# A change to a kernel

A Trainium2 kernel in raw Bass for eight cores. Each change is traced through the code before it is run; then its result is given, and at the end why.

## The inputs

The reference program's inputs, by name, type and shape, before any split over the cores:

~~~text
L0_attn_x: float32 [16, 256, 128]
L0_attn_in_proj_w: float32 [512, 128]
L0_attn_conv_w: float32 [256, 1, 4]
L0_attn_conv_b: float32 [256]
L0_attn_x_proj_w: float32 [40, 256]
L0_attn_dt_proj_w: float32 [256, 8]
L0_attn_dt_proj_b: float32 [256]
L0_attn_A_log: float32 [256, 16]
L0_attn_D: float32 [256]
L0_attn_out_proj_w: float32 [128, 256]
L0_attn_ln1_g: float32 [128]
L0_attn_ln1_b: float32 [128]
L0_attn_ln2_g: float32 [128]
L0_attn_ln2_b: float32 [128]
L0_attn_ffn_w1: float32 [512, 128]
L0_attn_ffn_b1: float32 [512]
L0_attn_ffn_w2: float32 [128, 512]
L0_attn_ffn_b2: float32 [128]
L0_ffn_Wg: float32 [8, 128, 512]
L0_ffn_Wu: float32 [8, 128, 512]
L0_ffn_Wd: float32 [8, 512, 128]
~~~

## The kernel

This version passes the check below. Parts that the changes do not touch are left out, as marked.

~~~python
from contextlib import ExitStack
import concourse.bass as bass
from concourse import mybir
F32 = mybir.dt.float32
F32R = mybir.dt.float32r
ALU = mybir.AluOpType
ACT = mybir.ActivationFunctionType
CORES = 8
P = 128
EPS = 1e-5
DMA = 16
TAPS = 4
NS = 16
# ... lines 14 to 32 left out
ACT_AT = {"split_hi 5": 2.5, "split_hi 6": 3, "split_down 0": 8.36, "split_down 1": 9, "split_hi 7": 9.39,
# ... lines 34 to 36 left out
POOL_AT = {"rsqrt 1 0": -0.89, "rsqrt 2 0": 4.11, "first 0": 5.5, "second 0": 7.25, "first 1": 9.11,
           "second 1": 11, "first 2": 14.5, "second 2": 15.74, "split_lo 5": 15.74, "first 3": 15.74,
           "split_lo 6": 15.74, "split_lo 7": 15.74, "split_down 0": 15.741, "residuals": 15.742,
           "rsqrt 1 1": 15.743, "split_down 1": 15.75, "split_down 2": 15.753, "split_down 3": 15.9,
           "split_down 4": 15.91, "rsqrt 2 1": 15.99, "split_down 5": 15.99, "split_down 6": 15.99,
           "split_down 7": 15.99}
def placed(table, start, end):
# ... lines 44 to 50 stand in the diff
    DI = win.shape[1] // 2
    NT = DI // P
    WIDE = NT * L
    FT = FF // P
    PAIRS = NE * FT // 2
# ... lines 56 to 61 stand in the diff
    NR = NS // 4
    TOTAL = NCH * NS
    SPLITS = range(PAIRS - 2, NCH * PAIRS - 2)
    assert DM == P and NT == 2 and NCH == 2 and NJ == 2 and WIDE == 512
    with ExitStack() as ctx:
        def sb(name, shape, dt=F32):
            return ctx.enter_context(nc.sbuf_tensor(name, shape, dt))
        def bank(name):
            return ctx.enter_context(nc.psum_tensor(name, [P, 512], F32))
        def sem(name):
            return ctx.enter_context(nc.semaphore(name))
        par = sb("par", [P, PACKED])
        a_neg = sb("a_neg", [P, NT, NS])
# ... lines 75 to 83 stand in the diff
        b2_rows = sb("b2_rows", [P, DM])
        w_stage = sb("w_stage", [P, STAGE_RING, 2, FF])
        w_hi = sb("w_hi", [P, NE, 2, FF], F32R)
        w_lo = sb("w_lo", [P, NE, 2, FF], F32R)
        w_down = sb("w_down", [P, NE, FF])
        ident = sb("ident", [P, P])
        ident_r = sb("ident_r", [P, P], F32R)
        diag_d = sb("diag_d", [P, NT, P])
        idle = sb("idle", [P, 256], mybir.dt.bfloat16)
        pick = sb("pick", [XP, BC])
        pick_r = sb("pick_r", [XP, BC], F32R)
        minus_half = sb("minus_half", [P, NJ])
        xf = sb("xf", [P, NCH, NJ, DM])
        xb = sb("xb", [P, NCH, NJ, DM])
        xn = sb("xn", [P, NCH, NJ, DM])
        xnT = sb("xnT", [P, NCH, TAPS - 1 + L])
        xc = sb("xc", [P, NCH, WIDE])
        sz = sb("sz", [P, NCH, WIDE])
# ... lines 102 to 108 stand in the diff
            dA = scans_only.enter_context(nc.sbuf_tensor("dA", [P, DA_RING, NT, L], F32))
            w = scans_only.enter_context(nc.sbuf_tensor("w", [P, W_RING, WIDE], F32))
        wd_hi = sb("wd_hi", [P, NE, FF], F32R)
        wd_lo = sb("wd_lo", [P, NE, FF], F32R)
        hm_hi = sb("hm_hi", [P, 2, 2 * L], F32R)
        hm_lo = sb("hm_lo", [P, 2, 2 * L], F32R)
# ... lines 115 to 121 stand in the diff
        hT = sb("hT", [P, L])
        fh = wconv
        x_hi = sb("x_hi", [P, NCH, L], F32R)
        x_lo = sb("x_lo", [P, NCH, L], F32R)
# ... lines 126 to 129 left out
        stats = sb("stats", [P, 4, NCH, NJ, 6])
        mv = sb("mv", [P, 4, NCH, NJ, 2])
        ve = sb("ve", [P, 4, NCH, NJ])
        rstd = sb("rstd", [P, 4, NCH, NJ])
        ps_g = [bank("ps_g0"), bank("ps_g1")]
        ps_u = [bank("ps_u0"), bank("ps_u1")]
        ps_m = bank("ps_m")
        ps_b = bank("ps_b")
        ps_c = bank("ps_c")
# ... lines 139 to 146 stand in the diff
        bc_stored, stored = sem("bc_stored"), sem("stored")
        b_loaded = [sem(f"b_loaded{r}") for r in range(B_RING)]
# ... lines 149 to 156 stand in the diff
        ln_rstd = [sem(f"ln_rstd{k}") for k in range(4)]
        ln_done = [sem(f"ln_done{k}") for k in range(4)]
        turned = [sem(f"turned{k}") for k in range(4)]
        xnT_ready, conv_done, z_done, xc_ready, sz_ready = (
            sem("xnT_ready"), sem("conv_done"), sem("z_done"), sem("xc_ready"), sem("sz_ready"))
        xproj_done, bc_hi, bc_ready, dt_done = sem("xproj_done"), sem("bc_hi"), sem("bc_ready"), sem("dt_done")
        dt_ready, u_ready = sem("dt_ready"), sem("u_ready")
        b_spread, b_copied, bc_rows, c_spread = sem("b_spread"), sem("b_copied"), sem("bc_rows"), sem("c_spread")
        w_first, dA_ready, w_ready, scanned, read_out, y_summed, dx_added, first_added, second_added, quad_added = (
            sem("w_first"), sem("dA_ready"), sem("w_ready"), sem("scanned"), sem("read_out"), sem("y_summed"), sem("dx_added"),
            sem("first_added"), [sem("second_added_pool"), sem("second_added_dve")], sem("quad_added"))
        y2_ready, out_done, x1_ready, xs_ready, hT_ready, xs1_ready = (
            sem("y2_ready"), sem("out_done"), sem("x1_ready"), sem("xs_ready"), sem("hT_ready"), sem("xs1_ready"))
        ffn1_done, fh_ready, ffn2_done, x2_ready = sem("ffn1_done"), sem("fh_ready"), sem("ffn2_done"), sem("x2_ready")
        x_hi_ready, x_lo_ready = sem("x_hi_ready"), sem("x_lo_ready")
        gates_full, ups_full, silu_ready, hm_ready, hm_hi_ready, hm_lo_ready, down_done = (
            sem("gates_full"), sem("ups_full"), sem("silu_ready"), sem("hm_ready"), sem("hm_hi_ready"),
            sem("hm_lo_ready"), sem("down_done"))
        yT_ready, res_ready = sem("yT_ready"), sem("res_ready")
        def col(name, k=0):
            return par[:, PACK[name][0] + k:PACK[name][0] + k + 1]
        def tile(t):
            return slice(t * L, (t + 1) * L)
        def blk(j):
            return slice(j * P, (j + 1) * P)
        def split_turn(e):
            return (e - SPLITS.start // 2) % NE
        def slot(c, n):
            return hc[:, (n + c * (n // 4)) % HC_RING, :]
        def since(eng, s, value):
            if value > 0:
                eng.wait_ge(s, value)
        def twice(a):
            return a.unsqueeze(1).to_broadcast([P, NT, L])
        def both(a):
            return a.rearrange("p (t l) -> p t l", t=NT)
        block = ctx.enter_context(nc.Block())
# ... lines 194 to 200 stand in the diff
                sp.dma_start(slot[:, 0, :], wg[e, :, :]).then_inc(done, DMA)
                sp.dma_start(slot[:, 1, :], wu[e, :, :]).then_inc(done, DMA)
            def load_down(e):
                sp.dma_start(w_down[:, e, :].rearrange("p (k d) -> p k d", d=DM),
                             wd[e, :, :].rearrange("(k p) d -> p k d", p=P)).then_inc(wd_loaded[e], DMA)
            def store_bc(c):
                sp.wait_ge(bc_rows, c + 1)
                sp.dma_start(bc_dram[c, :, :], bc_raw[:, :]).then_inc(bc_stored, DMA)
                sp.wait_ge(bc_stored, DMA * (c + 1))
            def load_b(c, q):
                g = c * NQ + q
                since(sp, w_ready, 2 * (g - B_RING) + 1)
                sp.dma_start(b_rep[:, g % B_RING, :].rearrange("p (i l) -> p i l", i=2),
                             bc_dram[c, 2 * q:2 * q + 2, :].unsqueeze(0).to_broadcast([P, 2, L])
                             ).then_inc(b_loaded[g % B_RING], DMA)
            def load_c(q):
                since(sp, read_out, NS + 2 * (q - C_RING + 1) if q >= C_RING else 0)
                sp.dma_start(c_rep[:, q % C_RING, :].rearrange("p (i l) -> p i l", i=2),
                             bc_dram[1, NS + 2 * q:NS + 2 * q + 2, :].unsqueeze(0).to_broadcast([P, 2, L])
                             ).then_inc(c_loaded[q % C_RING], DMA)
# ... lines 221 to 244 stand in the diff
            for q in range(NQ):
                load_b(1, q)
                load_c(q)
                if q == NQ - 3:
                    load_expert(6)
                    load_expert(7)
            for c in range(NCH):
                store(c)
            sp.wait_ge(stored, DMA * NCH)
        @block.tensor
        def _(pe):
            mm = nc.tensor.matmul
            def turn(k, c, dst, src):
                for j in range(NJ):
                    last = nc.tensor.transpose(dst[:, blk(j)], src[:, blk(j)], ident[:, :])
                last.then_inc(turned[k], 1)
            def wake(times, dst):
                pe.wait_ge(zeroed, 1)
                for _ in range(times):
                    mm(dst[:, 0:256], idle[:, 0:P], idle[:, :], start=True, stop=True)
            def turn1(c):
                pe.wait_ge(ln_done[0], c + 1)
                pe.wait_ge(ident_made, 1)
                turn(0, c, ps_g[c], xn[:, c, :, :].rearrange("p j d -> p (j d)"))
            def conv(c, t):
                if t == 0:
                    pe.wait_ge(xnT_ready, c + 1)
                since(pe, xc_ready, NT * (c - 1) + t + 1)
                for k in range(TAPS):
                    pe.wait_ge(wconv_made, k + 1)
                    last = mm(ps_u[t][:, 0:L], wconv[:, k, blk(t)], xnT[:, c, k:k + L],
                              start=(k == 0), stop=(k == TAPS - 1))
# ... lines 277 to 283 stand in the diff
                last.then_inc(z_done, 1)
# ... lines 285 to 302 stand in the diff
                              start=True, stop=True)
                last.then_inc(s, 1)
            def spread_b():
                pe.wait_ge(bc_ready, 1)
                spread(ps_b, 0, 0, b_spread)
# ... lines 308 to 314 stand in the diff
                if q == 0:
                    pe.wait_ge(dt_ready, NT)
                    pe.wait_ge(diag_made, NT)
                    for t in range(NT):
                        mm(ps_y[:, tile(t)], diag_d[:, t, :], xc[:, 0, tile(t)], start=(t == 0), stop=False)
                for n in (2 * q, 2 * q + 1):
                    pe.wait_ge(read_out, n + 1)
                    mm(ps_y[:, :], ident[:, :], slot(0, n), start=False, stop=n == NS - 1).then_inc(y_summed, 1)
            def sum_quad(r):
# ... lines 324 to 326 left out
                mm(ps_y[:, :], ident[:, :], slot(1, 4 * r), start=(r == 0), stop=(r == NR - 1)).then_inc(y_summed, 1)
            def add_in(a, dst):
                for j in range(NJ):
                    mm(dst[:, blk(j)], ident[:, :], a[:, j, :], start=(j == 0), stop=False)
            def out_proj(c, dst):
# ... lines 332 to 334 left out
                pe.wait_ge(tailw_loaded, 3 * DMA)
                for j in range(NJ):
                    for t in range(NT):
                        last = mm(dst[:, blk(j)], y2[:, t * L + j * P:t * L + (j + 1) * P], wout_sb[:, t, :],
                                  start=(c == 1 and j == 0 and t == 0), stop=(j == NJ - 1 and t == NT - 1))
                last.then_inc(out_done, 1)
            def turn23(k, c, dst):
                pe.wait_ge(ln_done[k], c + 1)
                turn(k, c, dst, xn[:, c, :, :].rearrange("p j d -> p (j d)"))
            def ffn1(c, f, dst):
                if f == 0:
                    pe.wait_ge(hT_ready, c + 1)
                mm(dst[:, 0:L], w1_sb[:, blk(f)], hT[:, :], start=True, stop=True).then_inc(ffn1_done, 1)
            def ffn2(c, f, dst):
                pe.wait_ge(fh_ready, FFT * c + f + 1)
                for j in range(NJ):
                    last = mm(dst[:, blk(j)], fh[:, f, blk(j)], w2_sb[:, f, :], start=(c == 1 and f == 0 and j == 0),
                              stop=(f == FFT - 1 and j == NJ - 1))
                if f == FFT - 1:
                    last.then_inc(ffn2_done, 1)
# ... lines 355 to 361 stand in the diff
                for part, dst, s in ((0, ps_g[p % 2], gates_full), (1, ps_u[p % 2], ups_full)):
                    for i in range(2):
                        f = blk(2 * half + i)
                        mm(dst[:, tile(i)], w_lo[:, e, part, f], x_hi[:, c, :], start=True, stop=False)
                        mm(dst[:, tile(i)], w_hi[:, e, part, f], x_hi[:, c, :], start=False, stop=False)
                        if p == 0 and part == 0 and i == 0:
                            pe.wait_ge(x_lo_ready, c + 1)
                        last = mm(dst[:, tile(i)], w_hi[:, e, part, f], x_lo[:, c, :], start=False, stop=True)
                    last.then_inc(s, 1)
            def down(c, p):
                g, (e, half) = c * PAIRS + p, divmod(p, 2)
                acc = ps_m[:, 0:L]
                if p == 0:
                    if c == 0:
                        pe.wait_ge(bc_ready, NCH)
# ... lines 377 to 387 left out
                for i in range(2):
                    f, t, stop = blk(2 * half + i), tile(i), g in (PAIRS - 1, SPLITS.stop - 1) and i == 1
                    if split:
                        mm(acc, wd_hi[:, e, f], hm_hi[:, p % 2, t], start=False, stop=False)
                        mm(acc, wd_hi[:, e, f], hm_lo[:, p % 2, t], start=False, stop=False)
                        last = mm(acc, wd_lo[:, e, f], hm_hi[:, p % 2, t], start=False, stop=stop)
                    else:
                        last = mm(acc, w_down[:, e, f], hm[:, p % 2, t], start=False, stop=stop)
                last.then_inc(down_done, 1)
            def down_turned(p, dst):
# ... lines 398 to 400 left out
                e, half = divmod(p, 2)
                pe.wait_ge(wd_loaded[e], DMA)
                for i in range(2):
                    for j in range(NJ):
                        last = mm(dst[:, blk(j)], hm[:, p % 2, i * L + j * P:i * L + (j + 1) * P],
                                  w_down[:, e, blk(2 * half + i)], start=(p == PAIRS - 2 and i == 0 and j == 0),
                                  stop=(p == PAIRS - 1 and i == 1 and j == NJ - 1))
                last.then_inc(down_done, 1)
            def add_turned(dst):
                pe.wait_ge(yT_ready, NCH)
                for j in range(NJ):
                    mm(dst[:, blk(j)], yT[:, blk(j)], ident[:, :], start=False, stop=False)
            def turn4(c, dst):
                pe.wait_ge(yT_ready, c + 1)
                turn(3, c, dst, yT)
# ... lines 416 to 428 stand in the diff
            z(0)
            z(1)
            spread_c(1)
            for q in range(NQ):
                sum_y(q)
                if q + 2 < NQ:
                    spread_c(q + 2)
# ... lines 436 to 442 stand in the diff
            pe.wait_ge(dt_ready, NT * NCH)
            turn23(1, 0, ps_u[0])
            pe.wait_ge(xs_ready, 1)
            add_in(xs[:, 0, :].rearrange("p (j d) -> p j d", d=DM), ps_g[0])
            wake(3, ps_m)
            for f, dst in enumerate((ps_g[1], ps_u[1], ps_m)):
                ffn1(0, f, dst)
# ... lines 450 to 453 left out
            wake(20, ps_m)
            turn23(2, 0, ps_g[1])
            wake(7, ps_m)
# ... lines 457 to 482 left out
        def _(act):
            fn = nc.scalar.activation
            def evac1(c):
                act.wait_ge(turned[0], c + 1)
                act.wait_ge(par_loaded, DMA)
                fn(xnT[:, c, TAPS - 1:], ps_g[c][:, 0:L], ACT.Identity, scale=col("g1"), bias=col("b1")).then_inc(xnT_ready, 1)
            def silu_x(c, t):
                act.wait_ge(conv_done, NT * c + t + 1)
                fn(xc[:, c, tile(t)], ps_u[t][:, 0:L], ACT.Silu, bias=col("conv_b", t)).then_inc(xc_ready, 1)
            def silu_z(c):
                act.wait_ge(z_done, c + 1)
                fn(sz[:, c, :], ps_g[c][:, :], ACT.Silu).then_inc(sz_ready, 1)
            def softplus(c):
                nc.scalar.preload_act_table_set("softplus")
                act.wait_ge(dt_done, c + 1)
                for t in range(NT):
                    fn(dt[:, c, tile(t)], ps_dt[c][:, tile(t)], ACT.Softplus, bias=col("dt_b", t)).then_inc(dt_ready, 1)
                nc.scalar.preload_act_table_set("exp_and_others")
            def exps(c, n):
                g = c * NS + n
# ... lines 503 to 521 stand in the diff
            def relu(c, f, src):
                act.wait_ge(ffn1_done, FFT * c + f + 1)
                since(act, ffn2_done, c)
                fn(fh[:, f, :], src[:, 0:L], ACT.Relu, bias=col("ffn_b1", f)).then_inc(fh_ready, 1)
            def split_x(c, src):
                act.wait_ge(turned[2], c + 1)
# ... lines 528 to 534 stand in the diff
                act.wait_ge(wd_loaded[e], DMA)
                fn(wd_hi[:, e, :], w_down[:, e, :], ACT.Copy).then_inc(wd_hi_made, 1)
            def silu(c, p):
                g = c * PAIRS + p
                act.wait_ge(gates_full, g + 1)
                since(act, hm_ready, g - 1)
                fn(sg[:, p % 2, :], ps_g[p % 2][:, :], ACT.Silu).then_inc(silu_ready, 1)
            def hm_high(g):
                act.wait_ge(hm_ready, g + 1)
                if g - 2 in SPLITS:
                    act.wait_ge(down_done, g - 1)
                    act.wait_ge(hm_lo_ready, g - 1 - SPLITS.start)
                fn(hm_hi[:, g % 2, :], hm[:, g % 2, :], ACT.Copy).then_inc(hm_hi_ready, 1)
            def take_sum(c):
# ... lines 549 to 570 stand in the diff
                        silu_x(1, t)
# ... lines 572 to 579 stand in the diff
            for n in range(NS):
                exps(1, n)
            nc.scalar.preload_act_table_set("silu_and_others")
            for g in range(NCH * PAIRS):
# ... lines 584 to 587 left out
                for name, numbers in placed(ACT_AT, g, g + 1):
                    if name == "split_hi":
                        split_hi(*numbers)
# ... lines 591 to 602 left out
        def _(dve):
            tt, ts, stt = nc.vector.tensor_tensor, nc.vector.tensor_scalar, nc.vector.scalar_tensor_tensor
            def ln_stats(k, c, src):
                for j in range(NJ):
                    last = nc.vector.bn_stats(stats[:, k, c, j, :], src[:, blk(j)])
                last.then_inc(ln_steps[k], 1)
                dve.wait_ge(ln_steps[k], 2 * c + 1)
                for j in range(NJ):
                    last = nc.vector.bn_aggr(mv[:, k, c, j, :], stats[:, k, c, j, :])
                last.then_inc(ln_steps[k], 1)
                dve.wait_ge(ln_steps[k], 2 * c + 2)
                ts(ve[:, k, c, :], mv[:, k, c, :, 1], EPS, None, ALU.add).then_inc(ln_var[k], 1)
            def ln_norm(k, c, dst, src):
                dve.wait_ge(ln_rstd[k], c + 1)
                for j in range(NJ):
                    last = ts(dst[:, j, :], src[:, blk(j)], mv[:, k, c, j, 0:1], rstd[:, k, c, j:j + 1],
                              ALU.subtract, ALU.mult)
                return last
# ... lines 621 to 625 left out
            def evac1(c):
                dve.wait_ge(turned[0], c + 1)
                dve.wait_ge(par_loaded, DMA)
                ts(xnT[:, c, TAPS - 1:], ps_g[c][:, 0:L], col("g1"), col("b1"), ALU.mult, ALU.add).then_inc(xnT_ready, 1)
            def norm1_end(c):
# ... lines 631 to 656 stand in the diff
                dve.wait_ge(dA_ready, g + 1)
                dve.wait_ge(*((w_ready, g) if g else (w_first, 1)))
                since(dve, read_out, g - H_RING + 1)
                nc.vector.tensor_tensor_scan(h[:, g % H_RING, :], dA[:, g % DA_RING, :, :].rearrange("p t l -> p (t l)"),
                                             w[:, g % W_RING, :], 0.0, ALU.mult, ALU.add).then_inc(scanned, 1)
            def read(c, n):
# ... lines 663 to 682 left out
                tt(both(slot(c, n)), both(h[:, g % H_RING, :]), twice(c_pair[:, tile(n % 2)]), ALU.mult).then_inc(read_out, 1)
# ... lines 684 to 689 left out
            def add_quad(r):
                dve.wait_ge(first_added, r + 1)
                if r == NR - 1:
                    dve.wait_ge(read_out, TOTAL)
                    tt(slot(1, 4 * r + 2), slot(1, 4 * r + 2), slot(1, 4 * r + 3), ALU.add).then_inc(second_added[1], 1)
# ... lines 695 to 697 left out
                tt(slot(1, 4 * r), slot(1, 4 * r), slot(1, 4 * r + 2), ALU.add).then_inc(quad_added, 1)
            def gate(c):
# ... lines 700 to 702 left out
                if c:
                    for t in range(NT):
                        stt(y2[:, tile(t)], xc[:, c, tile(t)], col("D", t), ps_y[:, tile(t)], ALU.mult, ALU.add).then_inc(dx_added, 1)
                    dve.wait_ge(dx_added, NT)
                tt(y2[:, :], y2[:, :] if c else ps_y[:, :], sz[:, c, :], ALU.mult).then_inc(y2_ready, 1)
            def norm2(c, src):
                dve.wait_ge(out_done, c + 1)
                if c:
                    tt(x1[:, :], flat(c), src[:, 0:L], ALU.add).then_inc(x1_ready, 1)
# ... lines 712 to 717 left out
            def residuals(src):
                dve.wait_ge(xb_ready, 1)
                tt(xs[:, 0, :], xb[:, 0, :, :].rearrange("p j d -> p (j d)"), src[:, 0:L], ALU.add).then_inc(xs_ready, 1)
            def norm3(c, src):
                dve.wait_ge(ffn2_done, c + 1)
                if c:
                    dve.wait_ge(xs1_ready, 1)
                    tt(x1[:, :], xs[:, c, :], src[:, 0:L], ALU.add).then_inc(x2_ready, 1)
# ... lines 726 to 731 left out
            def evac2(c, src):
                dve.wait_ge(turned[1], c + 1)
                ts(hT[:, :], src[:, 0:L], col("g2"), col("b2"), ALU.mult, ALU.add).then_inc(hT_ready, 1)
            def relu(c, f, src):
                dve.wait_ge(ffn1_done, FFT * c + f + 1)
# ... lines 737 to 743 stand in the diff
            def split_x(c, src):
                dve.wait_ge(x_hi_ready, c + 1)
                tt(x_lo[:, c, :], src[:, 0:L], x_hi[:, c, :].bitcast(F32), ALU.subtract).then_inc(x_lo_ready, 1)
            def times(c, p):
# ... lines 748 to 752 left out
                else:
                    since(dve, down_done, g - 1)
                tt(hm[:, p % 2, :], sg[:, p % 2, :], ps_u[p % 2][:, :], ALU.mult).then_inc(hm_ready, 1)
            def hm_low(g):
# ... lines 757 to 759 left out
                tt(hm_lo[:, g % 2, :], hm[:, g % 2, :], hm_hi[:, g % 2, :].bitcast(F32), ALU.subtract).then_inc(hm_lo_ready, 1)
            def norm4(c, src):
                if c == 0:
                    dve.wait_ge(turned[3], 1)
                else:
                    dve.wait_ge(down_done, NCH * PAIRS)
                ln_stats(3, c, src[:, 0:L])
# ... lines 767 to 796 stand in the diff
                for name, numbers in placed(DVE_AT, start, end):
                    if name == "scan":
                        scan(1, *numbers)
                    if name == "read":
# ... lines 801 to 805 left out
                    if name == "norm2":
                        norm2(1, ps_b)
# ... lines 808 to 838 left out
            for g in range(NCH * PAIRS):
# ... lines 840 to 844 left out
            norm4(1, ps_b)
            norm4_end(1, ps_b)
        @block.gpsimd
        def _(pool):
            tt = nc.gpsimd.tensor_tensor
# ... lines 850 to 855 stand in the diff
                q = c * NQ + n // 2
                if q == 0:
                    pool.wait_ge(b_copied, 1)
                else:
                    pool.wait_ge(b_loaded[q % B_RING], DMA * (q // B_RING + (q % B_RING > 0)))
                since(pool, scanned, g - W_RING + 1)
                tt(both(w[:, g % W_RING, :]), both(u[:, c, :]), twice(b_rep[:, q % B_RING, tile(n % 2)]),
                   ALU.mult).then_inc(w_ready, 1)
            def add(r, first, s):
                n = 4 * r + first
                pool.wait_ge(read_out, NS + n + 2)
                tt(slot(1, n), slot(1, n), slot(1, n + 1), ALU.add).then_inc(s, 1)
            def add_bias():
                pool.wait_ge(b2_loaded, DMA)
                for c in range(NCH):
                    pool.wait_ge(x_loaded[c], DMA)
                    tt(xb[:, c, :, :], xf[:, c, :, :], b2_rows[:, :].unsqueeze(1).to_broadcast([P, NJ, DM]),
                       ALU.add).then_inc(xb_ready, 1)
            def residuals():
                pool.wait_ge(xb_ready, NCH)
# ... lines 876 to 882 stand in the diff
                e = (SPLITS.start // 2 + k) % NE
                pool.wait_ge(wd_hi_made, k + 1)
                tt(wd_lo[:, e, :], w_down[:, e, :], wd_hi[:, e, :].bitcast(F32), ALU.subtract).then_inc(wd_lo_made, 1)
            nc.gpsimd.memset(minus_half[:, :], -0.5).then_inc(consts_made, 1)
            nc.gpsimd.memset(ident[:, :], 0.0).then_inc(pick_steps, 1)
# ... lines 888 to 890 left out
            nc.gpsimd.affine_select(out=ident[:, :], in_=ident[:, :], compare_op=ALU.not_equal, fill=1.0,
                                    base=0, pattern=[[-1, P]], channel_multiplier=1).then_inc(ident_made, 1)
            rsqrt(0, 0)
            for part in range(2):
                nc.gpsimd.affine_select(out=pick[:, :], in_=pick[:, :], compare_op=ALU.not_equal, fill=1.0,
                                        base=-part * LO, pattern=[[-1, BC]], channel_multiplier=1).then_inc(pick_steps, 1)
                pool.wait_ge(pick_steps, 3 + part)
            pool.wait_ge(ident_made, 1)
# ... lines 899 to 909 stand in the diff
                if n >= 0:
                    dbx(1, n)
                for name, numbers in placed(POOL_AT, n, n + 1):
# ... lines 913 to 918 left out
                    if name == "split_lo":
                        split_lo(*numbers)
# ... lines 921 to 926 left out
def kernel(L0_attn_x, L0_attn_in_proj_w, L0_attn_conv_w, L0_attn_conv_b, L0_attn_x_proj_w, L0_attn_dt_proj_w,
# ... lines 928 to 930 left out
    import numpy as np
    import concourse.bacc as bacc
    from concourse.bass_utils import run_bass_kernel_spmd
    def channels(a, tail=1):
        a = np.asarray(a).reshape(-1, P, tail)
        return a.transpose(1, 0, 2).reshape(P, -1)
    parts = {
        "g1": channels(L0_attn_ln1_g), "b1": channels(L0_attn_ln1_b),
        "g2": channels(L0_attn_ln2_g), "b2": channels(L0_attn_ln2_b),
        "conv_b": channels(L0_attn_conv_b), "dt_b": channels(L0_attn_dt_proj_b), "D": channels(L0_attn_D),
        "ffn_b1": channels(L0_attn_ffn_b1), "A_log": channels(L0_attn_A_log, NS),
    }
# ... lines 943 to 958 stand in the diff
        "ffn_b2": np.broadcast_to(np.asarray(L0_attn_ffn_b2), (P, P)),
        "wg": np.asarray(L0_ffn_Wg), "wu": np.asarray(L0_ffn_Wu), "wd": np.asarray(L0_ffn_Wd),
    }
    shared = {k: np.ascontiguousarray(v) for k, v in shared.items()}
    x = np.asarray(L0_attn_x)
    per = x.shape[0] // CORES
    in_maps = [{"x": np.ascontiguousarray(x[i * per:(i + 1) * per]), **shared} for i in range(CORES)]
    nc = bacc.Bacc("TRN2", target_bir_lowering=False, num_devices=1, dynamic_dma_scratch_size=1024)
    args = {k: nc.dram_tensor(k, v.shape, mybir.dt.from_np(v.dtype), kind="ExternalInput").ap()
            for k, v in in_maps[0].items()}
    out = nc.dram_tensor("out", in_maps[0]["x"].shape, F32, kind="ExternalOutput").ap()
    bc_dram = nc.dram_tensor("bc_dram", (per, 2 * NS, x.shape[1]), F32).ap()
    build(nc, **args, bc_dram=bc_dram, out=out)
    r = run_bass_kernel_spmd(nc, in_maps, core_ids=list(range(CORES)))
    return np.concatenate([r.results[i]["out"] for i in range(CORES)], axis=0)
~~~

## The check

Each version is built for the chip and then run in the instruction-level simulator with its race detector on. The run must end, and the outputs must be finite and agree with the reference within bounds. A version can fail by a data race, a semaphore race, a deadlock, NaN or inf, wrong values, a read of memory that it has not written, or a refusal by the build. The simulator fills memory that was never written with NaN and refuses most reads of bytes that still belong to an earlier tile. The race detector takes semaphore waits and drains, with what follows from them, as order. Queue order serves between TensorE's matmuls and transposes, except in the row-tile case below; on another engine it does not order a compute instruction's write after an earlier compute instruction's read, whatever the distance. It also counts as data races, when nothing orders them, two engines on one PSUM bank and 32-partition quadrant, reads included; two matmuls from different row tiles of one tiling mode into one bank and quadrant; and two Pool instructions in which different Q7 cores both read or both write the same 16 partitions, the cores being counted from each operand's start partition. A wait on an engine's compute instruction covers its earlier compute instructions. Most reads of SBUF or PSUM bytes last written under another tensor's name are refused, padding included.

## Change 1, to the kernel above

~~~diff
--- before.py
+++ after.py
@@ -44,7 +44,7 @@
     for key in sorted((k for k, at in table.items() if start <= at < end), key=table.get):
         name, *numbers = key.split()
         yield name, [int(n) for n in numbers]
-def build(nc, x, packed, conv_rows, win, xproj, dtproj, wout, w1, w2, ffn_b2, wg, wu, wd, bc_dram, out):
+def build(nc, x, packed, conv_rows, win, xproj, rank_w, wout, w1, w2, ffn_b2, wg, wu, wd, bc_dram, out):
     NCH, L, DM = x.shape
     NE, _, FF = wg.shape
     NJ = L // P
@@ -56,6 +56,7 @@
     FFT = w1.shape[1] // P
     BC = 2 * NS
     XP = xproj.shape[1]
+    RANK = rank_w.shape[0]
     LO = 64
     DA_RING, W_RING, H_RING, HC_RING, STAGE_RING, B_RING, C_RING = 14, 6, 3, 4, 3, 4, 4
     NQ = NS // 2
@@ -75,9 +76,9 @@
         win_sb = sb("win_sb", [P, 2 * DI])
         wconv = sb("wconv", [P, TAPS, DI])
         xproj_sb = sb("xproj_sb", [P, NT, XP])
-        dtw = sb("dtw", [XP, DI])
-        dtw_hi = sb("dtw_hi", [XP, DI], F32R)
-        dtw_lo = sb("dtw_lo", [XP, DI], F32R)
+        ones = sb("ones", [1, P])
+        wdt = sb("wdt", [P, NT, DI])
+        bc_raw = sb("bc_raw", [BC, L])
         wout_sb = sb("wout_sb", [P, NT, DM])
         w1_sb = sb("w1_sb", [P, FFT * P])
         w2_sb = sb("w2_sb", [P, FFT, DM])
@@ -102,7 +103,6 @@
         bc = sb("bc", [XP, NCH, L], F32R)
         dt = sb("dt", [P, NCH, WIDE])
         u = sb("u", [P, NCH, WIDE])
-        bc_raw = dtw[0:BC, :]
         b_rep = sb("b_rep", [P, B_RING, 2 * L])
         c_rep = sb("c_rep", [P, C_RING, 2 * L])
         with ExitStack() as scans_only:
@@ -115,7 +115,8 @@
         assert 2 * NE * FF + 4 * 2 * L == (DA_RING + W_RING) * WIDE
         h = sb("h", [P, H_RING, WIDE])
         hc = sb("hc", [P, HC_RING, WIDE])
-        conv_sb = hc[:, 0:2, :].rearrange("p a b -> p (a b)")
+        conv_row = hc[0:1, 0:2, :].rearrange("p a b -> p (a b)")
+        rank_sb = hc[0:RANK, 2, :]
         y2 = win_sb
         x1 = sb("x1", [P, L])
         xs = dt[:, :, 0:L]
@@ -139,8 +140,8 @@
         ps_y = bank("ps_y")
         ps_cs = [ps_c, ps_b]
         ps_dt = [ps_y, ps_u[0]]
-        par_loaded, conv_loaded, win_loaded = sem("par_loaded"), sem("conv_loaded"), sem("win_loaded")
-        xproj_loaded, dtw_loaded, tailw_loaded, b2_loaded, xb_ready = sem("xproj_loaded"), sem("dtw_loaded"), sem("tailw_loaded"), sem("b2_loaded"), sem("xb_ready")
+        par_loaded, conv_loaded, win_loaded, winz_loaded = sem("par_loaded"), sem("conv_loaded"), sem("win_loaded"), sem("winz_loaded")
+        xproj_loaded, rank_loaded, tailw_loaded, b2_loaded, xb_ready = sem("xproj_loaded"), sem("rank_loaded"), sem("tailw_loaded"), sem("b2_loaded"), sem("xb_ready")
         x_loaded = [sem(f"x_loaded{c}") for c in range(NCH)]
         stage_loaded = [sem(f"stage_loaded{r}") for r in range(STAGE_RING)]
         wd_loaded = [sem(f"wd_loaded{e}") for e in range(NE)]
@@ -149,8 +150,8 @@
         c_loaded = [sem(f"c_loaded{r}") for r in range(C_RING)]
         zeroed, ident_made, consts_made, pick_steps = sem("zeroed"), sem("ident_made"), sem("consts_made"), sem("pick_steps")
         a_exp, a_made, diag_made = sem("a_exp"), sem("a_made"), sem("diag_made")
-        wconv_made, dtw_split = sem("wconv_made"), sem("dtw_split")
-        w_hi_made, w_lo_made = sem("w_hi_made"), sem("w_lo_made")
+        taps_spread, wconv_made, wdt_done, wdt_ready = sem("taps_spread"), sem("wconv_made"), sem("wdt_done"), sem("wdt_ready")
+        w_hi_made, w_lo_made = [sem(f"w_hi_made{e}") for e in range(NE)], sem("w_lo_made")
         wd_hi_made, wd_lo_made = sem("wd_hi_made"), sem("wd_lo_made")
         ln_steps = [sem(f"ln_steps{k}") for k in range(4)]
         ln_var = [sem(f"ln_var{k}") for k in range(4)]
@@ -194,7 +195,8 @@
         @block.sync
         def _(sp):
             def load_expert(e):
-                since(sp, w_hi_made, e - STAGE_RING + 1)
+                if e >= STAGE_RING:
+                    sp.wait_ge(w_hi_made[e - STAGE_RING], 1)
                 since(sp, w_lo_made, e - STAGE_RING + 1)
                 slot = w_stage[:, e % STAGE_RING, :, :]
                 done = stage_loaded[e % STAGE_RING]
@@ -221,24 +223,25 @@
             def store(c):
                 sp.wait_ge(res_ready, c + 1)
                 sp.dma_start(out[c, :, :].rearrange("(j p) d -> p j d", p=P), res[:, c, :, :]).then_inc(stored, DMA)
-            for c in range(NCH):
+            def load_x(c):
                 sp.dma_start(xf[:, c, :, :], x[c, :, :].rearrange("(j p) d -> p j d", p=P)).then_inc(x_loaded[c], DMA)
-                if c == 0:
-                    sp.dma_start(win_sb[:, :], win).then_inc(win_loaded, DMA)
+            load_x(0)
+            sp.dma_start(win_sb[:, 0:DI], win[:, 0:DI]).then_inc(win_loaded, DMA)
+            load_x(1)
             sp.dma_start(xproj_sb[:, :, :], xproj.rearrange("(t p) n -> p t n", p=P)).then_inc(xproj_loaded, DMA)
-            sp.dma_start(dtw[:, :], dtproj).then_inc(dtw_loaded, DMA)
+            sp.dma_start(win_sb[:, DI:2 * DI], win[:, DI:2 * DI]).then_inc(winz_loaded, DMA)
             for e in range(STAGE_RING):
                 load_expert(e)
             store_bc(0)
             for q in range(1, B_RING):
                 load_b(0, q)
-            for e in range(STAGE_RING, 6):
-                load_expert(e)
             sp.dma_start(wout_sb[:, :, :], wout.rearrange("(t p) n -> p t n", p=P)).then_inc(tailw_loaded, DMA)
             sp.dma_start(w1_sb[:, :], w1).then_inc(tailw_loaded, DMA)
             sp.dma_start(w2_sb[:, :, :], w2.rearrange("(k p) n -> p k n", p=P)).then_inc(tailw_loaded, DMA)
             for q in range(B_RING, NQ):
                 load_b(0, q)
+            for e in range(STAGE_RING, 6):
+                load_expert(e)
             for e in range(NE):
                 load_down(e)
             store_bc(1)
@@ -277,7 +280,7 @@
                 last.then_inc(conv_done, 1)
             def z(c):
                 pe.wait_ge(xnT_ready, c + 1)
-                pe.wait_ge(win_loaded, DMA)
+                pe.wait_ge(winz_loaded, DMA)
                 for t in range(NT):
                     last = mm(ps_g[c][:, tile(t)], win_sb[:, DI + t * P:DI + (t + 1) * P],
                               xnT[:, c, TAPS - 1:], start=True, stop=True)
@@ -285,18 +288,30 @@
             def x_proj(c):
                 pe.wait_ge(xc_ready, NT * (c + 1))
                 pe.wait_ge(xproj_loaded, DMA)
-                since(pe, bc_ready, c)
+                pe.wait_ge(wdt_ready, 1)
+                since(pe, bc_rows, c)
                 for t in range(NT):
                     last = mm(ps_m[0:XP, 0:L], xproj_sb[:, t, :], xc[:, c, tile(t)], start=(t == 0), stop=(t == NT - 1))
                 last.then_inc(xproj_done, 1)
-            def dt_proj(c):
-                pe.wait_ge(bc_ready, c + 1)
-                pe.wait_ge(dtw_split, 2)
-                since(pe, xc_ready, NT * NCH * c)
+            def spread_taps():
+                pe.wait_ge(zeroed, 2)
+                pe.wait_ge(conv_loaded, DMA)
+                for i, dst in enumerate((ps_b, ps_c)):
+                    mm(dst[:, :], ones[:, :], conv_row[:, i * WIDE:(i + 1) * WIDE], start=True, stop=True).then_inc(taps_spread, 1)
+            def fold_dt():
+                pe.wait_ge(rank_loaded, DMA)
                 for t in range(NT):
-                    mm(ps_dt[c][:, tile(t)], dtw_hi[:, blk(t)], bc[:, c, :], start=True, stop=False)
-                    last = mm(ps_dt[c][:, tile(t)], dtw_lo[:, blk(t)], bc[:, c, :], start=False, stop=True)
-                last.then_inc(dt_done, 1)
+                    last = mm(ps_m[:, tile(t)], rank_sb[:, blk(t)], rank_sb[:, DI:2 * DI], start=True, stop=True)
+                last.then_inc(wdt_done, 1)
+            def dt_proj(c, k):
+                pe.wait_ge(xc_ready, NT * c + k + 1)
+                if k == 0:
+                    pe.wait_ge(wdt_ready, 1)
+                for t in range(NT):
+                    last = mm(ps_dt[c][:, tile(t)], wdt[:, k, blk(t)], xc[:, c, tile(k)], start=(k == 0 and t == 0),
+                              stop=(k == NT - 1 and t == NT - 1))
+                if k == NT - 1:
+                    last.then_inc(dt_done, 1)
             def spread(dst, c, n0, s):
                 for i in range(2):
                     last = mm(dst[:, tile(i)], pick_r[:, n0 + i:n0 + i + 1].to_broadcast([XP, P]), bc[:, c, :],
@@ -308,7 +323,7 @@
             def spread_c(q):
                 pe.wait_ge(bc_ready, 1)
                 if q == 1:
-                    pe.wait_ge(w_first, 1)
+                    pe.wait_ge(b_copied, 1)
                 since(pe, read_out, 2 * (q - 1))
                 spread(ps_cs[q % 2], 0, NS + 2 * q, c_spread)
             def sum_y(q):
@@ -355,7 +370,7 @@
             def up(c, p):
                 g, (e, half) = c * PAIRS + p, divmod(p, 2)
                 pe.wait_ge(w_lo_made, e + 1)
-                pe.wait_ge(w_hi_made, e + 1)
+                pe.wait_ge(w_hi_made[e], 1)
                 if p == 0:
                     pe.wait_ge(x_hi_ready, c + 1)
                 since(pe, hm_ready, g - 1)
@@ -416,13 +431,17 @@
             def front(c):
                 for t in range(NT):
                     conv(c, t)
-            wake(22, ps_b)
+            wake(12, ps_y)
+            spread_taps()
+            fold_dt()
+            wake(4, ps_y)
             turn1(0)
-            wake(6, ps_b)
+            wake(3, ps_y)
             front(0)
+            dt_proj(0, 0)
             turn1(1)
+            dt_proj(0, 1)
             x_proj(0)
-            dt_proj(0)
             spread_b()
             spread_c(0)
             front(1)
@@ -436,7 +455,8 @@
                 if q == 2:
                     x_proj(1)
                 if q == 3:
-                    dt_proj(1)
+                    for k in range(NT):
+                        dt_proj(1, k)
             out_proj(0, ps_g[0])
             pe.wait_ge(bc_rows, NCH)
             wake(24, ps_m)
@@ -503,19 +523,21 @@
                 act.wait_ge(dt_ready, NT * (c + 1))
                 if n == 0 and c == 0:
                     act.wait_ge(a_made, 1)
-                    act.wait_ge(zeroed, 3)
+                    act.wait_ge(zeroed, 4)
                 since(act, scanned, g - DA_RING + 1)
                 for t in range(NT):
                     last = fn(dA[:, g % DA_RING, t, 1:L], dt[:, c, t * L + 1:(t + 1) * L], ACT.Exp,
                               scale=a_neg[:, t, n:n + 1])
                 last.then_inc(dA_ready, 1)
             def copy_b():
-                act.wait_ge(b_spread, 1)
+                act.wait_ge(w_first, 1)
                 fn(b_rep[:, 0, L:2 * L], ps_b[:, L:2 * L], ACT.Copy).then_inc(b_copied, 1)
-            def take_bc(c):
-                act.wait_ge(bc_ready, c + 1)
-                since(act, bc_stored, DMA * c)
-                fn(bc_raw[:, :], ps_m[0:BC, 0:L], ACT.Copy).then_inc(bc_rows, 1)
+            def take_wdt():
+                act.wait_ge(wdt_done, 1)
+                fn(wdt[:, :, :].rearrange("p t n -> p (t n)"), ps_m[:, :], ACT.Copy).then_inc(wdt_ready, 1)
+            def diag(t):
+                act.wait_ge(ident_made, 1)
+                fn(diag_d[:, t, :], ident[:, :], ACT.Copy, scale=col("D", t)).then_inc(diag_made, 1)
             def evac2(c, src):
                 act.wait_ge(turned[1], c + 1)
                 fn(hT[:, :], src[:, 0:L], ACT.Identity, scale=col("g2"), bias=col("b2")).then_inc(hT_ready, 1)
@@ -528,7 +550,7 @@
                 fn(x_hi[:, c, :], src[:, 0:L], ACT.Copy).then_inc(x_hi_ready, 1)
             def split_hi(e):
                 act.wait_ge(stage_loaded[e % STAGE_RING], 2 * DMA * (e // STAGE_RING + 1))
-                fn(w_hi[:, e, :, :], w_stage[:, e % STAGE_RING, :, :], ACT.Copy).then_inc(w_hi_made, 1)
+                fn(w_hi[:, e, :, :], w_stage[:, e % STAGE_RING, :, :], ACT.Copy).then_inc(w_hi_made[e], 1)
             def split_down(k):
                 e = (SPLITS.start // 2 + k) % NE
                 act.wait_ge(scanned, TOTAL)
@@ -549,22 +571,28 @@
                 act.wait_ge(down_done, (PAIRS, SPLITS.stop)[c])
                 since(act, turned[3], c)
                 fn(yT[:, :], ps_m[:, 0:L], ACT.Copy).then_inc(yT_ready, 1)
+            act.dma_start(conv_row[:, :], conv_rows).then_inc(conv_loaded, DMA)
             act.dma_start(par[:, :], packed).then_inc(par_loaded, DMA)
-            act.dma_start(conv_sb, conv_rows).then_inc(conv_loaded, DMA)
+            act.dma_start(rank_sb[:, :], rank_w).then_inc(rank_loaded, DMA)
             act.dma_start(b2_rows[:, :], ffn_b2).then_inc(b2_loaded, DMA)
             nc.scalar.preload_act_table_set("exp_and_others")
             act.wait_ge(par_loaded, DMA)
             lo, hi = PACK["A_log"]
             fn(a_neg[:, :, :].rearrange("p t n -> p (t n)"), par[:, lo:hi], ACT.Exp).then_inc(a_exp, 1)
             nc.scalar.preload_act_table_set("silu_and_others")
+            take_wdt()
             evac1(0)
             for t in range(NT):
+                diag(t)
+            for t in range(NT):
                 silu_x(0, t)
-            take_bc(0)
             softplus(0)
-            copy_b()
             for n in range(NS):
                 exps(0, n)
+                if n == 0:
+                    copy_b()
+                if n == 5:
+                    split_hi(2)
                 if n == 9:
                     nc.scalar.preload_act_table_set("silu_and_others")
                     for t in range(NT):
@@ -572,8 +600,6 @@
                     silu_z(0)
                     silu_z(1)
                     nc.scalar.preload_act_table_set("exp_and_others")
-                if n == 12:
-                    take_bc(1)
             softplus(1)
             for e in range(3, 5):
                 split_hi(e)
@@ -631,26 +657,22 @@
                 ln_norm(0, c, xn[:, c, :, :], flat(c)).then_inc(ln_done[0], 1)
             def scale_taps():
                 dve.wait_ge(win_loaded, DMA)
-                dve.wait_ge(conv_loaded, DMA)
                 for k in range(TAPS):
-                    tt(wconv[:, k, :], win_sb[:, 0:DI], conv_sb[:, k * DI:(k + 1) * DI], ALU.mult).then_inc(wconv_made, 1)
-            def split_dtw():
-                dve.wait_ge(dtw_loaded, DMA)
-                nc.vector.tensor_copy(dtw_hi[:, :], dtw[:, :]).then_inc(dtw_split, 1)
-                dve.wait_ge(dtw_split, 1)
-                tt(dtw_lo[:, :], dtw[:, :], dtw_hi[:, :].bitcast(F32), ALU.subtract).then_inc(dtw_split, 1)
+                    dve.wait_ge(taps_spread, k // 2 + 1)
+                    tt(wconv[:, k, :], win_sb[:, 0:DI], (ps_b, ps_c)[k // 2][:, tile(k % 2)], ALU.mult).then_inc(wconv_made, 1)
             def split_bc(c):
                 dve.wait_ge(xproj_done, c + 1)
                 nc.vector.tensor_copy(bc[:, c, :], ps_m[0:XP, 0:L]).then_inc(bc_hi, 1)
                 dve.wait_ge(bc_hi, c + 1)
                 tt(bc[LO:XP, c, :], ps_m[LO:XP, 0:L], bc[LO:XP, c, :].bitcast(F32), ALU.subtract).then_inc(bc_ready, 1)
+                since(dve, bc_stored, DMA * c)
+                nc.vector.tensor_copy(bc_raw[:, :], ps_m[0:BC, 0:L]).then_inc(bc_rows, 1)
             def dt_x(c):
                 dve.wait_ge(dt_ready, NT * (c + 1))
                 tt(u[:, c, :], dt[:, c, :], xc[:, c, :], ALU.mult).then_inc(u_ready, 1)
             def dbx():
                 dve.wait_ge(u_ready, 1)
                 dve.wait_ge(b_spread, 1)
-                dve.wait_ge(b_copied, 1)
                 tt(both(w[:, 0, :]), both(u[:, 0, :]), twice(ps_b[:, 0:L]), ALU.mult).then_inc(w_first, 1)
             def scan(c, n):
                 g = c * NS + n
@@ -737,7 +759,7 @@
                 ts(fh[:, f, :], src[:, 0:L], col("ffn_b1", f), 0.0, ALU.add, ALU.max).then_inc(fh_ready, 1)
             def split_hi(e):
                 dve.wait_ge(stage_loaded[e % STAGE_RING], 2 * DMA * (e // STAGE_RING + 1))
-                nc.vector.tensor_copy(w_hi[:, e, :, :], w_stage[:, e % STAGE_RING, :, :]).then_inc(w_hi_made, 1)
+                nc.vector.tensor_copy(w_hi[:, e, :, :], w_stage[:, e % STAGE_RING, :, :]).then_inc(w_hi_made[e], 1)
             def high_x(c, src):
                 dve.wait_ge(turned[2], c + 1)
                 nc.vector.tensor_copy(x_hi[:, c, :], src[:, 0:L]).then_inc(x_hi_ready, 1)
@@ -767,30 +789,25 @@
             def norm4_end(c, src):
                 ln_norm(3, c, res[:, c, :, :], src[:, 0:L]).then_inc(res_ready, 1)
             nc.vector.memset(idle[:, :], 0.0).then_inc(zeroed, 1)
+            nc.vector.memset(ones[:, :], 1.0).then_inc(zeroed, 1)
             nc.vector.memset(dA[:, :, :, 0:1], 0.0).then_inc(zeroed, 1)
             nc.vector.memset(xnT[:, :, 0:TAPS - 1], 0.0).then_inc(zeroed, 1)
             norm1(0)
             norm1_end(0)
             scale_taps()
             norm1(1)
+            dve.wait_ge(a_exp, 1)
+            ts(a_neg[:, :, :], a_neg[:, :, :], -1.0, None, ALU.mult).then_inc(a_made, 1)
             norm1_end(1)
-            split_dtw()
             split_hi(0)
             evac1(1)
-            split_hi(1)
-            dve.wait_ge(par_loaded, DMA)
-            dve.wait_ge(ident_made, 1)
-            for t in range(NT):
-                ts(diag_d[:, t, :], ident[:, :], col("D", t), None, ALU.mult).then_inc(diag_made, 1)
             split_bc(0)
-            split_hi(2)
-            dve.wait_ge(a_exp, 1)
-            ts(a_neg[:, :, :], a_neg[:, :, :], -1.0, None, ALU.mult).then_inc(a_made, 1)
-            dt_x(0)
             dbx()
             for q in range(NQ):
                 scans(0, q)
                 reads(0, q)
+                if q == 0:
+                    split_hi(1)
                 if q == 3:
                     split_bc(1)
             def beside(start, end):
@@ -850,6 +867,9 @@
             def rsqrt(k, c):
                 pool.wait_ge(ln_var[k], c + 1)
                 tt(rstd[:, k, c, :], ve[:, k, c, :], minus_half[:, :], ALU.pow).then_inc(ln_rstd[k], 1)
+            def dt_x(c):
+                pool.wait_ge(dt_ready, NT * (c + 1))
+                tt(u[:, c, :], dt[:, c, :], xc[:, c, :], ALU.mult).then_inc(u_ready, 1)
             def dbx(c, n):
                 g = c * NS + n
                 pool.wait_ge(u_ready, c + 1)
@@ -876,7 +896,7 @@
                 pool.wait_ge(x1_ready, 1)
                 tt(xs[:, 1, :], x1[:, :], xb[:, 1, :, :].rearrange("p j d -> p (j d)"), ALU.add).then_inc(xs1_ready, 1)
             def split_lo(e):
-                pool.wait_ge(w_hi_made, e + 1)
+                pool.wait_ge(w_hi_made[e], 1)
                 tt(w_lo[:, e, :, :], w_stage[:, e % STAGE_RING, :, :], w_hi[:, e, :, :].bitcast(F32),
                    ALU.subtract).then_inc(w_lo_made, 1)
             def split_down(k):
@@ -899,11 +919,14 @@
             nc.gpsimd.tensor_copy(pick_r[:, :], pick[:, :]).then_inc(consts_made, 1)
             nc.gpsimd.tensor_copy(ident_r[:, :], ident[:, :]).then_inc(consts_made, 1)
             rsqrt(0, 1)
-            add_bias()
-            for e in range(3):
-                split_lo(e)
+            split_lo(0)
+            dt_x(0)
             for n in range(1, NS):
                 dbx(0, n)
+                if n == 4:
+                    add_bias()
+                if n in (6, 10):
+                    split_lo((n - 2) // 4)
             for e in range(3, 5):
                 split_lo(e)
             for n in range(-1, NS):
@@ -943,16 +966,14 @@
     xp = np.asarray(L0_attn_x_proj_w)
     dtw = np.asarray(L0_attn_dt_proj_w).T
     rank = dtw.shape[0]
-    half = np.concatenate([xp[rank:], xp[:rank]], axis=0)
+    half = xp[rank:]
     gap = np.zeros_like(xp, shape=(64 - len(half), xp.shape[1]))
-    no_bc = np.zeros_like(dtw, shape=(len(half) - rank, dtw.shape[1]))
-    no_gap = np.zeros_like(dtw, shape=(64 - len(half), dtw.shape[1]))
     shared = {
         "packed": np.concatenate([parts[k] for k in PACK], axis=1),
-        "conv_rows": np.broadcast_to(np.asarray(L0_attn_conv_w).reshape(-1, TAPS).T.reshape(1, -1), (P, TAPS * 2 * P)),
+        "conv_rows": np.asarray(L0_attn_conv_w).reshape(-1, TAPS).T.reshape(1, -1),
         "win": np.asarray(L0_attn_in_proj_w).T,
         "xproj": np.concatenate([half, gap, half], axis=0).T,
-        "dtproj": np.concatenate([no_bc, dtw, no_gap, no_bc, dtw], axis=0),
+        "rank_w": np.concatenate([xp[:rank], dtw], axis=1),
         "wout": np.asarray(L0_attn_out_proj_w).T,
         "w1": np.asarray(L0_attn_ffn_w1).T,
         "w2": np.asarray(L0_attn_ffn_w2).T,
~~~

### Trace

1. The hunks, in order.
   - `build` takes `rank_w` in place of `dtproj`, and `RANK` is new.
   - `dtw`, `dtw_hi` and `dtw_lo` go. `ones`, `wdt` and a separate `bc_raw` come.
   - `conv_sb` becomes `conv_row` (hc slots 0-1, partition 0) and `rank_sb` (hc slot 2).
   - New semaphores: `winz_loaded`, `rank_loaded`, `taps_spread`, `wdt_done`, `wdt_ready`. `w_hi_made` becomes a list of one per expert.
   - SP: `win` is loaded in halves, and experts 3-5 load after `load_b(0, 7)`.
   - PE: `z` waits on `winz_loaded`, `x_proj` waits on `wdt_ready` and `bc_rows`, `spread_taps` (ps_b, ps_c) and `fold_dt` (ps_m) are new, `dt_proj` goes per k, `spread_c(1)` waits on `b_copied`, and early wakes use ps_y.
   - ACT: `zeroed` 4, `copy_b` behind `w_first`, `take_wdt`, `diag`, `split_hi(2)`; `take_bc` goes.
   - DVE: `scale_taps` reads PSUM, `split_bc` writes `bc_raw`, `ones` is set, and `split_dtw`, the diag loop and `dt_x(0)` leave.
   - Pool: `dt_x(0)`; `add_bias` and `split_lo(1)`, `(2)` move inside the loop.
   - Host: `half`, `conv_rows` and `rank_w` change.

2. Shapes. WIDE = 512 and NT = 2 give L = 256 and DI = 256. `conv_row` is [1, 1024], matching TAPS·256 from the host. `rank_w` is [RANK, 256+256], filling slot 2's 512 columns. `half` is now B then C, taken as BC = 32 rows from `pick`'s columns, so XP = 32+32+32 = 96 and LO = 64 still begins the second copy. `bc[LO:XP]` is 32 partitions in quadrant 2. `ps_m[0:BC]` holds B and C, and `NS + 2*q` picks C. Consistent.

3. Is the folded weight right? `fold_dt` writes `ps_m[:, tile(t)]` = xp_rank[:, blk(t)]ᵀ @ dtw, indexed [x channel, dt channel]. `take_wdt` copies it so that `wdt[:, t, :]` is x block t. `dt_proj(c, k)` uses `wdt[:, k, blk(t)]` against `xc[:, c, tile(k)]` and sums over k: the same product. Both `fold_dt` matmuls have `start=True`. By the Trainium skill's PSUM page, the second clears bits of the bank but not data, so columns 0-255 survive.

4. `dt_proj` flags: (k0,t0) start clears the bank; (k0,t1) finds clear bits and overwrites; k1 adds to both. `turn1(1)`, between the k's, goes to ps_g[1]. For c=1 no matmul to ps_u[0] falls between. Values agree.

5. ps_y and ps_u[0]. The early wakes write ps_y on PE alone, and `dt_proj(0,0)` starts afresh. ACT reads it in `softplus(0)` and `sum_y(0)` waits `dt_ready` NT. For c=1, `dt_proj(1,0)` waits `xc_ready` 3, the increment of `silu_x(1,0)`, which is the last reader of ps_u[0]. Waiting for 4 is unnecessary at k=0, since `silu_x(1,1)` reads ps_u[1]. Closed.

6. ps_b and ps_c in `scale_taps`. PE fills ps_b (`taps_spread` 1), then ps_c (2); DVE reads k=0,1 from ps_b after 1 and k=2,3 from ps_c after 2. Different banks overlap at most. The next PE writes are `spread_b` and `spread_c(0)`, both after `bc_ready` 1, a later DVE instruction. Each multiply has one PSUM input. `ones` is set at `zeroed` 2, for which PE waits, and `conv_loaded` covers the row.

7. Reuse of ps_b: dbx and `copy_b` both read it. Formerly DVE waited on `b_copied`; now ACT waits `w_first`, so the two reads are ordered. `spread_c(1)` waits `b_copied`, which follows both. Pool `dbx(0,1)` waits `b_copied`, and `load_b(0,4)` overwrites slot 0 only after `w_ready` 1. No collision.

8. ps_m. `fold_dt` → `take_wdt` → `wdt_ready`, which `x_proj(0)` awaits. `split_bc` reads three times, the last raising `bc_rows`. `x_proj(1)` waits `bc_rows` 1, and `wake(24, ps_m)` follows `bc_rows` NCH. `down` still waits only `bc_ready` NCH, but stands after that `bc_rows` wait on PE.

9. `bc_raw`: DVE writes it after `bc_stored` ≥ 16·c, and SP stores after `bc_rows` c+1. For c=1 DVE waits 16, and `store_bc(0)` needs only `bc_rows` 1.

10. hc reuse. Do the reads that write slots 0-2 follow PE's reads of `conv_row` and `rank_sb`? DVE itself waited `taps_spread` 2. `wdt_done` reaches DVE through ACT's `take_wdt`, then `dA_ready`. Both DMAs are waited for by PE. Same tensor name throughout.

11. Deadlock at the start. DVE's `evac1(1)` needs `turned[0]` 2; PE's `turn1(1)` stands behind `dt_proj(0,0)`, which needs `silu_x(0,0)`, behind `diag` (`ident_made`, Pool) and `take_wdt`. `conv(0)` needs `wconv_made`, earlier on DVE. `norm1_end(1)` needs Pool's `rsqrt(0,1)`, before `split_lo(0)`. Then `split_bc(0)`; `dbx` needs `u_ready` from Pool after softplus. ACT does `exps(0,0)` before `copy_b`, and needs `a_made`, earlier on DVE. No cycle.

12. Deadlock in the middle. Pool at n=6 waits `w_hi_made[1]`, given by DVE after q=0. At n=10 it waits `w_hi_made[2]`, given by ACT at n=5. SP's `load_b(0,7)` waits `w_ready` 7, and dbx n=7 follows `split_lo(1)`. `load_expert(5)` waits `w_lo_made` 3, after dbx n=10, whose `load_b(0,5)` is already issued. `split_bc(1)` after q=3 needs `x_proj(1)` at PE q=2, which needs `xc_ready` 4 from ACT at n=9; the ring of 14 lets ACT arrive. `store_bc(1)` follows. Closed.

13. Semaphore order. ACT's `split_hi(2)` and DVE's `split_hi(1)` could have been unordered on one count; separate semaphores end that. `w_lo_made` belongs to Pool alone, in order 0 to 7. `u_ready`: Pool's first increment is awaited by DVE's `dbx`, so a later DVE increment is ordered. `diag_made`, `bc_rows` and `taps_spread` each have one engine.

14. `a_neg` is negated in place on DVE after `a_exp`, and exps wait `a_made`. `zeroed` 4 covers both the dA and xnT memsets. `xb_ready` moves to n=4, and its printed users wait for it. Pool's `dt_x` has all operands in SBUF at partition 0.

15. `diag` passes `scale=col("D", t)` to a Copy. The ScalarE page allows a [128,1] pointer scale, though special operand handling of Copy leaves a little doubt. `par_loaded` was waited for earlier on ACT.

16. `z` reads columns DI onward after `winz_loaded`; `scale_taps` reads the first half after `win_loaded`. Closed.

17. Space: out go 3·1024 B of dtw and 64 B of xproj columns; in come 512 + 2048 + 1024 B. Net is +448 B per partition. Printed buffers are large, but lines 126-129 are left out, so the total cannot be formed.

18. No fault is found. The riskiest access is the double read of ps_b by DVE and ACT, closed by `act.wait_ge(w_first, 1)` and `pe.wait_ge(b_copied, 1)`. Residual doubt is the 448 bytes and the Copy scale. The forecast is a pass.

Verdict before the run: it passes the check (chance of passing: 80 in 100).

### Result

The version passed the check.

## Why change 1 passed

A near version failed with a semaphore race:

~~~text
SemaphoreRace: Pool (I-2174) waits for semaphore $143 w_hi_made >= 2, which can be met by Activation (I-1198) (incremented it to 2) and also by DVE (I-1585) (incremented it to 3): on hardware the wait may pass after either.
~~~

From that version to this one:

~~~diff
--- before.py
+++ after.py
@@ -152,5 +152,5 @@
         a_exp, a_made, diag_made = sem("a_exp"), sem("a_made"), sem("diag_made")
         taps_spread, wconv_made, wdt_done, wdt_ready = sem("taps_spread"), sem("wconv_made"), sem("wdt_done"), sem("wdt_ready")
-        w_hi_made, w_lo_made = sem("w_hi_made"), sem("w_lo_made")
+        w_hi_made, w_lo_made = [sem(f"w_hi_made{e}") for e in range(NE)], sem("w_lo_made")
         wd_hi_made, wd_lo_made = sem("wd_hi_made"), sem("wd_lo_made")
         ln_steps = [sem(f"ln_steps{k}") for k in range(4)]
@@ -196,5 +196,6 @@
         def _(sp):
             def load_expert(e):
-                since(sp, w_hi_made, e - STAGE_RING + 1)
+                if e >= STAGE_RING:
+                    sp.wait_ge(w_hi_made[e - STAGE_RING], 1)
                 since(sp, w_lo_made, e - STAGE_RING + 1)
                 slot = w_stage[:, e % STAGE_RING, :, :]
@@ -370,5 +371,5 @@
                 g, (e, half) = c * PAIRS + p, divmod(p, 2)
                 pe.wait_ge(w_lo_made, e + 1)
-                pe.wait_ge(w_hi_made, e + 1)
+                pe.wait_ge(w_hi_made[e], 1)
                 if p == 0:
                     pe.wait_ge(x_hi_ready, c + 1)
@@ -550,5 +551,5 @@
             def split_hi(e):
                 act.wait_ge(stage_loaded[e % STAGE_RING], 2 * DMA * (e // STAGE_RING + 1))
-                fn(w_hi[:, e, :, :], w_stage[:, e % STAGE_RING, :, :], ACT.Copy).then_inc(w_hi_made, 1)
+                fn(w_hi[:, e, :, :], w_stage[:, e % STAGE_RING, :, :], ACT.Copy).then_inc(w_hi_made[e], 1)
             def split_down(k):
                 e = (SPLITS.start // 2 + k) % NE
@@ -759,5 +760,5 @@
             def split_hi(e):
                 dve.wait_ge(stage_loaded[e % STAGE_RING], 2 * DMA * (e // STAGE_RING + 1))
-                nc.vector.tensor_copy(w_hi[:, e, :, :], w_stage[:, e % STAGE_RING, :, :]).then_inc(w_hi_made, 1)
+                nc.vector.tensor_copy(w_hi[:, e, :, :], w_stage[:, e % STAGE_RING, :, :]).then_inc(w_hi_made[e], 1)
             def high_x(c, src):
                 dve.wait_ge(turned[2], c + 1)
@@ -896,5 +897,5 @@
                 tt(xs[:, 1, :], x1[:, :], xb[:, 1, :, :].rearrange("p j d -> p (j d)"), ALU.add).then_inc(xs1_ready, 1)
             def split_lo(e):
-                pool.wait_ge(w_hi_made, e + 1)
+                pool.wait_ge(w_hi_made[e], 1)
                 tt(w_lo[:, e, :, :], w_stage[:, e % STAGE_RING, :, :], w_hi[:, e, :, :].bitcast(F32),
                    ALU.subtract).then_inc(w_lo_made, 1)
~~~

The near version broke at the weight split, now shared out differently: DVE does `split_hi(0)` and `split_hi(1)` (the second after `q == 0`), ACT does `split_hi(2)` at `n == 5`, and Pool's `split_lo(1)` comes at `n == 6`. Nothing in the printed lines orders ACT's split of expert 2 against DVE's split of expert 1.

With one shared count, Pool's `pool.wait_ge(w_hi_made, e + 1)` for e = 1 asks for 2. The message shows Activation raising `w_hi_made` to 2 and DVE raising it to 3. Pool could then pass on expert 2's increment and subtract `w_hi[:, 1, :, :]` before DVE's write to it was known to be complete. The message names only instruction ids, but the printed order fixes the two increments as `split_hi(2)` and `split_hi(1)`: ACT reaches `n == 5` only after `copy_b` has waited for `w_first`, which DVE raises after `split_hi(0)`, so `split_hi(0)` makes the count 1, ACT's first split makes it 2 and DVE's second makes it 3.

This version has `[sem(f"w_hi_made{e}") for e in range(NE)]`. Both `split_hi` functions raise `w_hi_made[e]`, and Pool waits `w_hi_made[e]` for 1, so only the split of that same expert can meet the wait. `load_expert` and `up` use the same indexed semaphore. The deciding rule comes from the message: a wait must not be satisfiable by either of two unordered increments. `w_lo_made` keeps one count safely, since Pool alone raises it, in order.

On a chip. No chip run of this version is shown, and a pass in the simulator leaves that open.

The trace in hindsight. The forecast was right. Step 13 decided it: it names ACT's `split_hi(2)` and DVE's `split_hi(1)` as unordered on one count and the separate semaphores as what ends that. Step 18 ranks the `ps_b` reads as riskier, though the near run broke on step 13's pair. Step 17's "64 B" of `xproj` columns, and so its +448 B, needs a rank of 8, which the shape of `L0_attn_dt_proj_w` gives; its total lacks left-out lines. The result settles both open doubts for the build and simulator: the space fits, and `ACT.Copy` with `scale=col("D", t)` is accepted with agreeing values.

To carry over. When work counted on one semaphore is divided between two engines with no order between them, check whether a wait for a given item can be met by the other engine's increment; a semaphore per item removes that.
